# A change to a kernel

A Trainium2 kernel in raw Bass. Each change is traced through the code before it is run; then its result is given, and at the end why.

## The inputs

From the reference program:

~~~python
kernel_name = 'mk_xattn_ffn_d2_seqx_r8_c8e7ea'
~~~

The reference program's inputs, by name, type and shape:

~~~text
x: float32 [8, 128, 256]
ctx_2048: float32 [8, 128, 256]
L0_xattn_ssm_kernel: float32 [16, 256]
L0_xattn_D: float32 [16]
L0_ffn_Wr: float32 [256, 8]
L0_ffn_Wg: float32 [8, 256, 256]
L0_ffn_Wu: float32 [8, 256, 256]
L0_ffn_Wd: float32 [8, 256, 256]
L1_xattn_theta_w: float32 [64, 128]
L1_xattn_theta_b: float32 [64]
L1_xattn_phi_w: float32 [64, 128]
L1_xattn_phi_b: float32 [64]
L1_xattn_g_w: float32 [64, 128]
L1_xattn_g_b: float32 [64]
L1_xattn_ln_gamma: float32 [64, 256]
L1_xattn_ln_beta: float32 [64, 256]
L1_xattn_out_w: float32 [128, 64]
L1_xattn_out_b: float32 [128]
L1_ffn_gate_w: float32 [32, 256]
L1_ffn_w11: float32 [32, 128, 256]
L1_ffn_w33: float32 [32, 128, 256]
L1_ffn_w22: float32 [32, 256, 128]
L1_ffn_sw1: float32 [256, 256]
L1_ffn_sw2: float32 [256, 256]
L1_ffn_sw3: float32 [256, 256]
~~~

## The kernel

This version passes the check below. Parts that the changes do not touch are left out, as marked.

~~~python
from contextlib import ExitStack
import concourse.bass as bass
from concourse import mybir
P = 128
B, S, D = 8, 128, 256
TOK = B * S
KB = D // P
HALF = TOK // 2
HEADS, HD = 16, 8
PAIRS = HD * HD
KPAD = P - 1 + D + 1
UP_W = 2 * D
LAT = 64
E0, UNITS0 = 8, 16
E1, UNITS1 = 32, 34
GROUPS, GSIZE, TOPG, TOPK1 = 8, 4, 4, 6
ROUTE_SCALE = 2.5
SWIGLU_LIMIT = 7.0
EPS = 1e-5
TILES, TILE = (3, 2), (104, 112)
CHUNK = tuple(c * t for c, t in zip(TILES, TILE))
# ... lines 22 to 42 stand in the diff
    ACT = mybir.ActivationFunctionType
# ... lines 44 to 46 left out
        base = t[:]
        return bass.AP(base.tensor, base.offset + offset, [list(base.ap[0])] + [list(d) for d in dims])
    with ExitStack() as stack:
        def sb(name, shape, dt=f32):
            return stack.enter_context(nc.sbuf_tensor(name, shape, dt))
        def sem(name):
            return stack.enter_context(nc.semaphore(name))
        x_sb = sb("x_sb", [P, B, D])
        h_sb = sb("h_sb", [P, B, D])
        ctx_sb = sb("ctx_sb", [P, B, D])
        ident = sb("ident", [P, P])
# ... lines 58 to 70 left out
        up_raw = [sb(f"up_raw{i}", [P, UP_W]) for i in range(4)]
        down_raw = [sb(f"down_raw{i}", [P, D]) for i in range(4)]
        w_hi = [sb(f"w_hi{i}", [P, UP_W], f32r) for i in range(2)]
        w_lo = [sb(f"w_lo{i}", [P, UP_W], f32r) for i in range(2)]
        yT = sb("yT", [P, KB, TOK])
# ... lines 76 to 88 left out
        mask = sb("mask", [P, B, E1])
        rank = [sb(f"rank{i}", [P, B, 16 + E1]) for i in range(2)]
        nth = sb("nth", [P, B, E1])
        cum = [sb(f"cum{i}", [P, 4 + B, E1]) for i in range(2)]
        cend = [sb(f"cend{i}", [P, 16 + E1]) for i in range(2)]
        past = sb("past", [1, MAXC[1] + 2 - FIXED_CHUNKS[1], E1])
        before = sb("before", [P, P])
        ones = sb("ones", [P, P])
        slot_f = sb("slot_f", [P, B, E1])
        pick = [sb(f"pick{i}", [P, B, E1]) for i in range(2)]
        slot_k = sb("slot_k", [P, B])
        slot_i = sb("slot_i", [P, TOPK1, B], i32)
        chunk_no = sb("chunk_no", [1, MAXC[1] + 2])
        expert_f = sb("expert_f", [1, MAXC[1] + 2])
        extra_f = sb("extra_f", [1, MAXC[1] + 2])
        is_last = sb("is_last", [1, MAXC[1] + 2])
# ... lines 105 to 123 stand in the diff
        theta_b = sb("theta_b", [LAT, 1])
# ... lines 125 to 139 left out
        spread = sb("spread", [LAT, B])
        veps2 = sb("veps2", [LAT, B])
        rstd2 = sb("rstd2", [LAT, B])
        shift2 = sb("shift2", [LAT, B])
# ... lines 144 to 154 stand in the diff
        ctxr_sb = scoped("ctxr_sb", [P, KB, B, P])
# ... lines 156 to 166 left out
        up_copy = [scoped(f"up_copy{i}", [P, HALF]) for i in range(2)]
        silu_g = [scoped(f"silu_g{i}", [P, HALF]) for i in range(2)]
        hid = [scoped(f"hid{i}", [P, HALF]) for i in range(2)]
# ... lines 170 to 175 left out
        banks = stack.enter_context(nc.psum_tensor("banks", [P, 8 * 512], f32))
        bank = [banks[:, i * 512:(i + 1) * 512] for i in range(8)]
# ... lines 178 to 188 left out
        att_turned, q_copied = sem("att_turned"), sem("q_copied")
        kv_made, conv_done, prod_made, head_done = sem("kv_made"), sem("conv_done"), sem("prod_made"), sem("head_done")
        x_added = sem("x_added")
        hT_turned, hT_hi_made, hT_lo_made = sem("hT_turned"), sem("hT_hi_made"), sem("hT_lo_made")
        rw_hi_made, rw_split = sem("rw_hi_made"), sem("rw_split")
        lgT_done, lgT_copied, mask_made, ranked = sem("lgT_done"), sem("lgT_copied"), sem("mask_made"), sem("ranked")
        cum_made = sem("cum_made")
        nth_made, pool_step = sem("nth_made"), sem("pool_step")
        table_made, h_staged, slots_made = (sem(n) for n in ("table_made", "h_staged", "slots_made"))
        rows_sent = [sem(f"rows_sent{k}") for k in range(TOPK1)]
        s_u_copied = sem("s_u_copied")
        rows_init = sem("rows_init")
# ... lines 201 to 209 stand in the diff
                self.down_in = [sem(f"down_in{n}_{i}") for i in range(4)]
                self.rows_in = [sem(f"rows_in{n}_{i}") for i in range(4 // UPE[n])]
                self.sent = [sem(f"sent{n}_{i}") for i in range(4 // UPE[n])]
# ... lines 213 to 218 left out
        th_done, th_copied, ph_done, ph_copied, gx_done, gx_copied = (sem(n) for n in (
            "th_done", "th_copied", "ph_done", "ph_copied", "gx_done", "gx_copied"))
# ... lines 221 to 226 left out
        z_made, zg_made, zb_made, relu_made, w_done, ctx_added = (sem(n) for n in (
            "z_made", "zg_made", "zb_made", "relu_made", "w_done", "ctx_added"))
        out_done = sem("out_done")
        pre_in = sem("pre_in")
# ... lines 231 to 237 stand in the diff
        def chunk_of(n, i, r, ahead):
# ... lines 239 to 268 left out
        def wait_normed(eng, k, batches):
            eng.wait_ge(normed[1], 6 * k + min(batches, 4) + max(batches - 6, 0))
            if batches > 4:
# ... lines 272 to 286 stand in the diff
            if is_pre(n, c):
                return pre_in, 32 * PRES
# ... lines 289 to 296 left out
        PARTS = ((2, 4), (2, 2, 2, 2, 4, 4))
        def used(n, k):
            return sum(PARTS[0][:-1]) * n + sum(PARTS[n][:k])
# ... lines 300 to 306 stand in the diff
            sp.dma_start(skip_col[:], skip_d).then_inc(filt_in, 16)
            sp.dma_start(x_sb[:, 4:8], x_d[4:8].rearrange("b s d -> s b d")).then_inc(x_in[1], 16)
            sp.dma_start(ctxr_sb[:, 0], ctxr_d[0]).then_inc(ctxr_in, 16)
            sp.dma_start(ctxr_sb[:, 1], ctxr_d[1]).then_inc(ctxr_in, 16)
            sp.wait_ge(filt_summed, 1)
            sp.dma_start(filt_s, filt_row[:]).then_inc(filt_out, 16)
            sp.wait_ge(filt_out, 16)
            def load_toeplitz(h):
                src = bass.AP(filt_s.tensor, filt_s.offset + h * KPAD, [[1, P], [1, D]])
                sp.dma_start(toep[h % TOEPS][:], src).then_inc(toep_in[h % TOEPS], 16)
# ... lines 317 to 336 stand in the diff
                f, upe = ffns[n], UPE[n]
                if n == 1:
# ... lines 339 to 359 stand in the diff
                    if isinstance(i, int):
                        c = chunk_of(n, i, r, 0)[0]
                        return c, c + ahead, c + ahead
                    if last:
                        t = r // upe
# ... lines 365 to 376 stand in the diff
                    sp.dma_start(dst, src).then_inc(done, 16)
                for r in range(4):
                    load(up_raw[r][:], of_unit(up_d, r // upe, r % upe), f.up_in[r])
                for r in range(2 * n, 4):
                    load(down_raw[r][:], of_unit(down_d, r // upe, r % upe), f.down_in[r])
                for c in range(2 // upe):
# ... lines 383 to 389 stand in the diff
                def step(i, r, first, last):
# ... lines 391 to 443 left out
        def _(pool):
# ... lines 445 to 476 left out
            nc.gpsimd.affine_select(out=before[:], in_=ones[:], compare_op=ALU.is_gt, fill=0.0, base=0,
                                    pattern=[[1, P]], channel_multiplier=-1)
# ... lines 479 to 509 stand in the diff
                while far < ne:
                    pool.wait_ge(pool_step, pool_count[0])
                    nc.gpsimd.tensor_tensor(rank[1 - at][:, :, 16:16 + ne], rank[at][:, :, 16:16 + ne],
                                            rank[at][:, :, 16 - far:16 - far + ne], ALU.add).then_inc(pool_step, 1)
# ... lines 514 to 522 stand in the diff
                        if k == 0:
# ... lines 524 to 530 stand in the diff
                        return
# ... lines 532 to 538 left out
                    for t in range(TILES[n]):
                        nc.gpsimd.indirect_dma_start(
                            out=y_s[n], out_offset=bass.IndirectOffsetOnAxis(ap=place[slot][0:TILE[n], t:t + 1], axis=0),
                            in_=y_sb[slot][0:TILE[n], t, :], in_offset=None, bounds_check=TOPK[n] * TOK - 1,
                            oob_is_err=False).then_inc(f.sent[slot], 16)
                def step(i, r, first, last):
                    if not (first and r == 0):
                        send(i, r, -1)
# ... lines 547 to 552 stand in the diff
                    nc.gpsimd.tensor_tensor(x_sb[:], x_sb[:], ctx_sb[:], ALU.add).then_inc(ctx_added, 1)
# ... lines 554 to 575 left out
        def _(act):
# ... lines 577 to 589 left out
            def load_table(func, place):
                nc.scalar.activation(idle[:, place:place + 1], ident[0:1, 0:1], func)
# ... lines 592 to 597 left out
            for c in range(4):
                act.wait_ge(att_turned, c + 1)
                for blk in range(KB):
                    src = bank[c][:].rearrange("p (b k h i) -> p k b h i", b=2, k=KB, i=HD)[:, blk]
# ... lines 602 to 615 stand in the diff
                    act.wait_ge(hT_turned, 4 * n + c + 1)
                    half, k = c // 2, c % 2
# ... lines 618 to 626 left out
                else:
# ... lines 628 to 656 stand in the diff
                        act.wait_ge(f.xT_turned, c + 1)
                        par = cslot % 2
# ... lines 659 to 691 left out
                turns = run_steps(act, n, step)
# ... lines 693 to 698 stand in the diff
                    nc.scalar.activation(thT[0:LAT, 2 * c:2 * c + 2].rearrange("p b t -> p (b t)"), bank[c][0:LAT, :],
# ... lines 700 to 747 left out
        def _(dve):
            count = [0]
            def link(ins):
                count[0] += 1
                ins.then_inc(dve_step, 1)
                dve.wait_ge(dve_step, count[0])
# ... lines 754 to 789 left out
            def add_banks(turned, wait, first_bank, added=0):
                for c in range(4):
                    dve.wait_ge(turned, wait + c)
                    dst = x_sb[:, 2 * c:2 * c + 2].rearrange("p b d -> p (b d)")
                    ins = nc.vector.tensor_tensor(dst, dst, bank[first_bank + c][:], ALU.add)
                    ins.then_inc(x_added, 1)
                    if added:
                        statistics(c, added)
                        norm_step(1, c)
# ... lines 799 to 827 left out
            for h in range(HEADS):
# ... lines 829 to 837 stand in the diff
                    if far < 4:
                        link(ins)
                ins.then_inc(cum_made, 1)
            for n in range(2):
# ... lines 842 to 871 left out
                else:
# ... lines 873 to 913 left out
# ... lines 914 to 920 stand in the diff
                within = bank[7][:, 0:B * ne].rearrange("p (b e) -> p b e", e=ne)
# ... lines 922 to 930 left out
                link(nc.vector.scalar_tensor_tensor(out=jump[:, 0:ne], in0=before_e, scalar=float(CHUNK[n]),
                                                    in1=jump_row[n][:], op0=ALU.mult, op1=ALU.add))
# ... lines 933 to 939 stand in the diff
                    ahead, per_turn, added = 2 // UPE[n], PER_TURN[n], float(ADDED[n])
# ... lines 941 to 969 left out
                    link(nc.vector.scalar_tensor_tensor(out=experts_i[n][:, 0:count], in0=extra[:, ahead:],
                                                        scalar=float(ne), in1=expert[:, 0:count], op0=ALU.mult,
# ... lines 972 to 1005 stand in the diff
                        dve.wait_ge(f.x_hi_made, c + 1)
                        par = cslot % 2
# ... lines 1008 to 1017 left out
                    nc.vector.tensor_tensor(w_lo[slot % 2][:], up_home(n, c, slot), w_hi[slot % 2][:].bitcast(f32),
# ... lines 1019 to 1024 stand in the diff
# ... lines 1025 to 1044 left out
                for k in range(TOPK[n]):
                    parts = PARTS[n][k]
                    w = B // parts
                    for i in range(parts):
                        dve.wait_ge(y_in_done[k % 3][i], y_loaded(n, k, i))
# ... lines 1050 to 1055 stand in the diff
                        if n == 0 and k == last_k:
# ... lines 1057 to 1146 left out
        def _(pe):
# ... lines 1148 to 1177 left out
            def three_passes(out, w, xs, start, stop):
                (wh, wl), (xh, xl) = w, xs
                nc.tensor.matmul(out, wh, xh, start=start, stop=False)
                nc.tensor.matmul(out, wh, xl, start=False, stop=False)
                return nc.tensor.matmul(out, wl, xh, start=False, stop=stop)
            for n in range(2):
# ... lines 1184 to 1202 left out
                for b in range(B):
                    if b % 4 == 0:
                        pe.wait_ge(lgT_copied, 2 * n + b // 4 + 1)
                    last = nc.tensor.transpose(bank[6][:, b * 2 * ne:(b + 1) * 2 * ne],
# ... lines 1207 to 1257 stand in the diff
                        return
# ... lines 1259 to 1281 left out
                def down(i, r, ahead):
# ... lines 1283 to 1290 left out
                    for t in range(TILES[n]):
                        last = nc.tensor.matmul(y_home(n, cslot % 2, t),
                                                hid[slot % 2][:, t * TILE[n]:(t + 1) * TILE[n]], down_home(n, c, slot),
                                                start=first_unit and t % 2 == 0, stop=last_unit and t in (1, TILES[n] - 1),
                                                skip_group_check=True)
                    last.then_inc(f.down_done, 1)
# ... lines 1297 to 1302 stand in the diff
                    if first_unit and not (isinstance(c, int) and c < back):
                        pe.wait_ge(f.x_split, c - back + 1)
                    turn_rows(i, r, 2)
                def step(i, r, first, last):
                    if first:
                        if n == 0 and r == 2:
# ... lines 1309 to 1314 stand in the diff
                        ahead_of(r, lambda t: turn_later(i, t))
# ... lines 1316 to 1322 left out
                if n == 1:
# ... lines 1324 to 1330 stand in the diff
                        .then_inc(th_done, 1)
# ... lines 1332 to 1418 left out
    def halves(w):
        return w.reshape(-1, D, KB, P).transpose(0, 2, 1, 3).reshape(-1, D, P)
# ... lines 1421 to 1444 left out
    ins = [nc.dram_tensor(f"in_{k}", a.shape, mybir.dt.from_np(a.dtype), kind="ExternalInput").ap()
           for k, a in arrays.items()]
# ... lines 1447 to 1453 left out
~~~

## The check

Each version is built for the chip and then run in the instruction-level simulator with its race detector on. The run must end, and the outputs must be finite and agree with the reference within bounds. A version can fail by a data race, a semaphore race, a deadlock, NaN or inf, wrong values, a read of memory that it has not written, or a refusal by the build. The simulator fills memory that was never written with NaN and refuses most reads of bytes that still belong to an earlier tile. The race detector takes semaphore waits and drains, with what follows from them, as order. Queue order serves between TensorE's matmuls and transposes, except in the row-tile case below; on another engine it does not order a compute instruction's write after an earlier compute instruction's read, whatever the distance. It also counts as data races, when nothing orders them, two engines on one PSUM bank and 32-partition quadrant, reads included; two matmuls from different row tiles of one tiling mode into one bank and quadrant; and two Pool instructions in which different Q7 cores both read or both write the same 16 partitions, the cores being counted from each operand's start partition. A wait on an engine's compute instruction covers its earlier compute instructions. Most reads of SBUF or PSUM bytes last written under another tensor's name are refused, padding included.

## Change 1, to the kernel above

~~~diff
--- before.py
+++ after.py
@@ -22,21 +22,37 @@
 TOPK = (2, TOPK1)
 EXPERTS = (E0, E1)
 UPE = (2, 1)
-MAXC = tuple(-(-(TOK * k // c + e) * u // 4) * 4 // u for k, e, u, c in zip(TOPK, EXPERTS, UPE, CHUNK))
+DENSE = (2, 4)
+SPARSE = tuple(e - d for e, d in zip(EXPERTS, DENSE))
+MAXC = tuple(-(-(TOK * k // c + e) * u // 4) * 4 // u for k, e, u, c in zip(TOPK, SPARSE, UPE, CHUNK))
 ROW0 = (0, MAXC[0] * CHUNK[0])
 PER_TURN = tuple(4 // u for u in UPE)
-ADDED = tuple(e - t for e, t in zip(EXPERTS, PER_TURN))
-PRE = ((0, 0), (11, 23))
+ADDED = tuple(e - t for e, t in zip(SPARSE, PER_TURN))
+PRE = ((0, 0), (11, 11 + 4))
 PRES = PRE[1][1] - PRE[1][0]
 FIXED_CHUNKS = tuple(a - t for a, t in zip(ADDED, PER_TURN))
 BUFS = 3
-EARLY, INIT1 = 24, 12
+EARLY, INIT1 = 24, 8
 TOEPS = 4
 ROW = D + 4
 NOWHERE = 1 << 24
+OUTSIDE = 1 << 22
 LOWEST = -3.0e38
 TAKEN = 9.0
 PAD = -5.0
+UNITS, HALVES, SUMS = [], [], []
+for n in range(2):
+    units, halves, sums = [], [], []
+    for e in ([] if n == 0 else [None]) + list(range(DENSE[n])):
+        parts = 2 if e is None or n == 0 else 1
+        for half in range(2):
+            halves += [(len(units) + p, half, len(sums), p == 0, p == parts - 1) for p in range(parts)]
+            sums.append((e, half))
+        units += [(e, p) for p in range(parts)]
+    UNITS.append(units)
+    HALVES.append(halves)
+    SUMS.append(sums)
+SHARED = 2
 def build(nc, x_d, ctx_d, ctxr_d, filt_d, skip_d, wr_d, up0_d, down0_d, theta_d, theta_b_d, phi_d, phi_b_d, g_d, g_b_d,
           gamma_d, beta_d, outw_d, outb_d, gate_d, up1_d, down1_d, out_d, filt_s, rows_s, y0_s, y1_s):
     f32, f32r, i32 = mybir.dt.float32, mybir.dt.float32r, mybir.dt.int32
@@ -105,19 +121,22 @@
         ends_f = sb("ends_f", [1, E1])
         last_f = sb("last_f", [1, 1])
         shift_f = sb("shift_f", [1, 1])
-        main_row = [sb(f"main_row{i}", [P, e]) for i, e in enumerate(EXPERTS)]
-        jump_row = [sb(f"jump_row{i}", [P, e]) for i, e in enumerate(EXPERTS)]
+        main_row = [sb(f"main_row{i}", [P, e]) for i, e in enumerate(SPARSE)]
+        jump_row = [sb(f"jump_row{i}", [P, e]) for i, e in enumerate(SPARSE)]
         jump = sb("jump", [P, E1])
-        ids = sb("ids", [P, TOPK1 - BUFS, B], i32)
+        ids = sb("ids", [P, TOPK1, B])
+        missing = sb("missing", [P, B])
         experts_i = [sb(f"experts_i{i}", [1, MAXC[1]], i32) for i in range(2)]
         more_f = sb("more_f", [1, 1])
         more_i = [sb(f"more_i{i}", [1, 1], i32) for i in range(2)]
         staged = sb("staged", [P, B, BUFS, ROW])
-        pre_own = sb("pre_own", [P, PRES - 4, 3 * D])
+        dense_hi = [sb(f"dense_hi{i}", [P, UP_W], f32r) for i in range(4)]
+        dense_lo = [sb(f"dense_lo{i}", [P, UP_W], f32r) for i in range(4)]
+        dense_down = [sb(f"dense_down{i}", [P, D]) for i in range(4)]
         empty = sb("empty", [P, ROW])
         yT_rows = yT[:].rearrange("p k t -> p (k t)").rearrange("p (b d) -> p b d", d=D)
         y_in = [h_sb[:], yT_rows] + [staged[:, :, k, 0:D] for k in range(BUFS)]\
-            + [pre_own[:].rearrange("p e w -> p (e w)")[:, 0:B * D].rearrange("p (b d) -> p b d", d=D)]
+            + [ctx_sb[:]]
         theta_sb = sb("theta_sb", [P, LAT])
         phi_sb = sb("phi_sb", [P, LAT])
         gw_sb = sb("gw_sb", [P, LAT])
@@ -144,11 +163,9 @@
         avg = sb("avg", [LAT, LAT])
         thT = sb("thT", [P, B, D])
         def pre_home(e):
-            own, e = PRES - 4, e - PRE[1][0]
-            if e < own:
-                return pre_own[:, e]
-            flat = (ctx_sb, thT)[(e - own) // 2][:].rearrange("p b d -> p (b d)")
-            return flat[:, (e - own) % 2 * 3 * D:((e - own) % 2 + 1) * 3 * D]
+            e = e - PRE[1][0]
+            flat = (ctx_sb, thT)[e // 2][:].rearrange("p b d -> p (b d)")
+            return flat[:, e % 2 * 3 * D:(e % 2 + 1) * 3 * D]
         scope = stack.enter_context(ExitStack())
         def scoped(name, shape, dt=f32):
             return scope.enter_context(nc.sbuf_tensor(name, shape, dt))
@@ -201,9 +218,10 @@
         logits_done, act_gate_in, act_gate_out = sem("logits_done"), sem("act_gate_in"), sem("act_gate_out")
         y_in_done = [[sem(f"y_in_done{k}_{i}") for i in range(4 if k else 2)] for k in range(3)]
         y_in_used = sem("y_in_used")
-        s_up_in, s_w_hi, s_w_split, s_g_done, s_u_done, s_silu, s_hid, s_down, yT_copied, y_turned = (sem(n) for n in (
-            "s_up_in", "s_w_hi", "s_w_split", "s_g_done", "s_u_done", "s_silu", "s_hid", "s_down", "yT_copied",
-            "y_turned"))
+        s_up_in, s_w_hi, s_w_split, s_g_done, s_u_done, s_silu, s_hid, s_down, dense_in, sum_added = (
+            sem(n) for n in (
+                "s_up_in", "s_w_hi", "s_w_split", "s_g_done", "s_u_done", "s_silu", "s_hid", "s_down", "dense_in",
+                "sum_added"))
         class Ffn:
             def __init__(self, n):
                 self.up_in = [sem(f"up_in{n}_{i}") for i in range(4)]
@@ -231,7 +249,7 @@
         block = stack.enter_context(nc.Block())
         up_d, down_d, y_s = [up0_d, up1_d], [down0_d, down1_d], [y0_s, y1_s]
         MAXT = [MAXC[n] * UPE[n] // 4 for n in range(2)]
-        MINT = [EXPERTS[n] * UPE[n] // 4 for n in range(2)]
+        MINT = [SPARSE[n] * UPE[n] // 4 for n in range(2)]
         FIXED = [MINT[n] - 2 for n in range(2)]
         def step_slot(i, r, ahead):
             return (r + ahead) % 4, i + (r + ahead) // 4
@@ -272,15 +290,30 @@
                 eng.wait_ge(normed[0], 2 * k + min(batches - 4, 2))
         def gate_up(n, r):
             if n == 0:
-                return bank[2 * r], bank[2 * r + 1]
-            return bank[r][:, 0:CHUNK[1]], bank[r][:, CHUNK[1]:2 * CHUNK[1]]
+                return bank[4 - 2 * r], bank[5 - 2 * r]
+            return bank[4 + r][:, 0:CHUNK[1]], bank[4 + r][:, CHUNK[1]:2 * CHUNK[1]]
         def turned(n, par):
             if n == 0:
-                return banks[:, 4 * 512:6 * 512].rearrange("p (k c) -> p k c", k=KB)[:, :, 0:CHUNK[0]]
-            return bank[2 + par][:, 0:KB * CHUNK[1]].rearrange("p (k c) -> p k c", k=KB)
+                return banks[:, 6 * 512:8 * 512].rearrange("p (k c) -> p k c", k=KB)[:, :, 0:CHUNK[0]]
+            return bank[6 + par][:, 0:KB * CHUNK[1]].rearrange("p (k c) -> p k c", k=KB)
         def y_home(n, par, t):
-            first = 6 * 512 if n == 0 else (4 + par) * 512
+            first = par * 512 * n
             return banks[0:TILE[n], first + t * D:first + (t + 1) * D]
+        def count_of(table, n):
+            return sum(len(t) for t in table[:n])
+        def raw_home(n, u):
+            if n == 1 and u >= SHARED:
+                return up_raw[2 + u % 2][:]
+            return up_raw[u][:]
+        def split_home(n, u):
+            if n == 1 and u < SHARED:
+                return w_hi[u][:], w_lo[u][:]
+            return dense_hi[u - SHARED * n][:], dense_lo[u - SHARED * n][:]
+        def sum_down(n, u):
+            return down_raw[u][:] if n == 1 and u < SHARED else dense_down[u - SHARED * n][:]
+        def sum_home(half, b):
+            first = half * 1024 + b * D
+            return banks[:, first:first + D]
         def is_pre(n, c):
             return isinstance(c, int) and PRE[n][0] <= c < PRE[n][1]
         def weights_in(f, n, kind, c, slot, filled):
@@ -300,7 +333,7 @@
         def y_loaded(n, k, i):
             return 16 * sum(1 for m in range(n + 1) for j in range(k % 3, (k if m == n else TOPK[m] - 1) + 1, 3)
                             if i < PARTS[m][j])
-        X_ATT0, X_FFN0, X_ATT1, X_END = 4, 8, 12, 20
+        X_ATT0, X_FFN0, X_ATT1, X_END = 4, 8, 12, 16
         @block.sync
         def _(sp):
             sp.dma_start(filt_row[:], filt_d).then_inc(filt_in, 16)
@@ -317,20 +350,36 @@
             for h in range(TOEPS):
                 load_toeplitz(h)
             sp.dma_start(ctx_sb[:], ctx_d.rearrange("b s d -> s b d")).then_inc(ctx_in, 16)
+            def load_dense(n, units):
+                for u in units:
+                    e, part = UNITS[n][u]
+                    second = n == 1 and u >= SHARED + 2
+                    sp.dma_start(raw_home(n, u), (up0_d, up1_d)[n][e * UPE[n] + part])                        .then_inc(s_up_in if second else dense_in, 16)
+            def load_dense_down(n):
+                for u, (e, part) in enumerate(UNITS[n]):
+                    if e is not None:
+                        sp.dma_start(sum_down(n, u), (down0_d, down1_d)[n][e * UPE[n] + part]).then_inc(dense_in, 16)
+            def zero_y(n):
+                for k in range(min(DENSE[n], TOPK[n])):
+                    sp.dma_start((y0_s, y1_s)[n][k * TOK:(k + 1) * TOK].rearrange("(b p) d -> p b d", p=P),
+                                 empty[:, 0:D].unsqueeze(1).to_broadcast([P, B, D])).then_inc(rows_init, 16)
+            load_dense(0, range(len(UNITS[0])))
+            load_dense_down(0)
             chunk_rows = [rows_s[ROW0[n]:ROW0[n] + MAXC[n] * CHUNK[n]] for n in range(2)]
             rows_v = [chunk_rows[n].rearrange("(c p) w -> p c w", p=TILE[n]) for n in range(2)]
             def empty_rows(n, chunk, count):
                 sp.dma_start(rows_v[n][:, chunk * TILES[n]:(chunk + count) * TILES[n]],
                              empty[0:TILE[n]].unsqueeze(1).to_broadcast([TILE[n], count * TILES[n], ROW]))\
                     .then_inc(rows_init, 16)
-            INIT = MAXC[0] // (HEADS // 2 - 1)
             sp.wait_ge(pool_made, EMPTY_MADE)
             for i in range(1, HEADS // 2):
                 for h in (2 * i + TOEPS - 2, 2 * i + TOEPS - 1):
                     if h < HEADS:
                         sp.wait_ge(conv_done, h - TOEPS + 1)
                         load_toeplitz(h)
-                empty_rows(0, (i - 1) * INIT, INIT)
+                if 2 * i <= MAXC[0]:
+                    empty_rows(0, 2 * i - 2, 2)
+            zero_y(0)
             for c in range(0, EARLY, INIT1):
                 empty_rows(1, c, INIT1)
             for n in range(2):
@@ -339,21 +388,27 @@
                     for u in range(2):
                         sp.dma_start(up_raw[u][:], up1_d[E1 + u]).then_inc(s_up_in, 16)
                         sp.dma_start(down_raw[u][:], down1_d[E1 + u]).then_inc(s_up_in, 16)
+                    sp.wait_ge(s_down, len(HALVES[0]))
+                    load_dense(1, range(SHARED, len(UNITS[1]))[0:2])
+                    load_dense_down(1)
+                    zero_y(1)
                     for c in range(EARLY, MAXC[1], INIT1):
                         empty_rows(1, c, INIT1)
+                    if DENSE[1]:
+                        sp.wait_ge(s_w_split, len(UNITS[0]) + SHARED + 2)
+                        load_dense(1, range(SHARED + 2, len(UNITS[1])))
                     for e in range(*PRE[1]):
                         if e == PRE[1][1] - 4:
                             sp.wait_ge(ctx_added, 1)
                             sp.wait_ge(th_done, 4)
                         if e == PRE[1][1] - 2:
                             sp.wait_ge(sc_done, B)
-                        sp.dma_start(pre_home(e)[:, 0:UP_W], up1_d[e]).then_inc(pre_in, 16)
-                        sp.dma_start(pre_home(e)[:, UP_W:UP_W + D], down1_d[e]).then_inc(pre_in, 16)
+                        sp.dma_start(pre_home(e)[:, 0:UP_W], up1_d[DENSE[1] + e]).then_inc(pre_in, 16)
+                        sp.dma_start(pre_home(e)[:, UP_W:UP_W + D], down1_d[DENSE[1] + e]).then_inc(pre_in, 16)
                 def wait_sent(c):
                     k = min(c, TOPK[n] - 1)
                     sp.wait_ge(rows_sent[k], 16 * B * (2 if n == 1 and k < TOPK[0] else 1))
-                if n == 1:
-                    sp.wait_ge(s_w_split, 2)
+                sp.wait_ge(s_w_split, count_of(UNITS, n + 1))
                 rows = chunk_rows[n].rearrange("(c t p) w -> c p t w", t=TILES[n], p=TILE[n])
                 def units(i, r, last):
                     ahead = 2 // upe
@@ -365,12 +420,13 @@
                         return ADDED[n] + t, ADDED[n] + t + ahead, MAXC[n] - PER_TURN[n] + t + ahead
                     c = chunk_of(n, i, r, 0)[0]
                     code = sp.value_load(experts_i[n][0:1, bass.ds(c - FIXED_CHUNKS[n], 1)], min_val=0,
-                                         max_val=MAXC[n] * EXPERTS[n] ** 2 - 1)
-                    return code % EXPERTS[n], (code // EXPERTS[n]) % EXPERTS[n], code // EXPERTS[n] ** 2
+                                         max_val=MAXC[n] * SPARSE[n] ** 2 - 1)
+                    return code % SPARSE[n], (code // SPARSE[n]) % SPARSE[n], code // SPARSE[n] ** 2
                 def of_unit(w, e, part):
+                    first = DENSE[n] * upe + part
                     if isinstance(e, int):
-                        return w[n][e * upe + part]
-                    return w[n][bass.ds(e * upe + part, 1)].squeeze(0)
+                        return w[n][e * upe + first]
+                    return w[n][bass.ds(e * upe + first, 1)].squeeze(0)
                 def rows_of(c):
                     return rows[c] if isinstance(c, int) else rows[bass.ds(c, 1)].squeeze(0)
                 def load(dst, src, done):
@@ -383,7 +439,7 @@
                     wait_sent(c)
                     load(rowbuf[c][0:TILE[n], 0:TILES[n]], rows_of(c), f.rows_in[c])
                 if n == 1:
-                    sp.wait_ge(s_down, 4)
+                    sp.wait_ge(s_down, len(HALVES[0]) + 2 * SHARED)
                     for r in range(2):
                         load(down_raw[r][:], of_unit(down_d, r, 0), f.down_in[r])
                 held = [None]
@@ -479,31 +535,34 @@
             nc.gpsimd.iota(chunk_no[:], pattern=[[1, MAXC[1] + 2]], base=0, channel_multiplier=0,
                            allow_small_or_imprecise_dtypes=True)
             for n in range(2):
-                c, first, last, add = CHUNK[n], ADDED[n], MAXC[n] - PER_TURN[n], EXPERTS[n] - PER_TURN[n]
+                c, first, last, add = CHUNK[n], ADDED[n], MAXC[n] - PER_TURN[n], SPARSE[n] - PER_TURN[n]
                 for table, step, base, base_last in ((main_row[n], c, 0, last * c),
                                                      (jump_row[n], -c, (first - 1) * c, (first - 1 - last) * c)):
                     nc.gpsimd.iota(table[:, 0:add], pattern=[[step, add]], base=base, channel_multiplier=0,
                                    allow_small_or_imprecise_dtypes=True)
-                    nc.gpsimd.iota(table[:, add:EXPERTS[n]], pattern=[[step, PER_TURN[n]]], base=base_last,
+                    nc.gpsimd.iota(table[:, add:SPARSE[n]], pattern=[[step, PER_TURN[n]]], base=base_last,
                                    channel_multiplier=0, allow_small_or_imprecise_dtypes=True)
-            nc.gpsimd.iota(ids[:], pattern=[[TOK, TOPK1 - BUFS], [P, B]], base=BUFS * TOK, channel_multiplier=1)
-            nc.gpsimd.iota(staged[:, :, :, D + 1].bitcast(i32), pattern=[[P, B], [TOK, BUFS]], base=0,
-                           channel_multiplier=1)
+            nc.gpsimd.iota(ids[:], pattern=[[TOK, TOPK1], [P, B]], base=0, channel_multiplier=1,
+                           allow_small_or_imprecise_dtypes=True)
             nc.gpsimd.memset(staged[:, :, :, D + 2:ROW], 0.0)
             nc.gpsimd.memset(avg[:], 1.0 / LAT).then_inc(pool_made, 1)
+            def split_units(n):
+                first = count_of(UNITS, n)
+                for u in range(len(UNITS[n])):
+                    high, low = split_home(n, u)
+                    pool.wait_ge(s_w_hi, first + u + 1)
+                    nc.gpsimd.tensor_tensor(low, raw_home(n, u), high.bitcast(f32), ALU.subtract)\
+                        .then_inc(s_w_split, 1)
             pool_count = [0]
             pool.wait_ge(dve_consts, 1)
             for n in range(2):
                 f = ffns[n]
-                if n == 1:
-                    for u in range(2):
-                        pool.wait_ge(s_w_hi, u + 1)
-                        nc.gpsimd.tensor_tensor(w_lo[u][:], up_raw[u][:], w_hi[u][:].bitcast(f32), ALU.subtract)\
-                            .then_inc(s_w_split, 1)
                 power(1 if n == 0 else 3)
-                ne = EXPERTS[n]
+                if n == 0:
+                    split_units(0)
+                ne = SPARSE[n]
                 pool.wait_ge(mask_made, n + 1)
-                src, far = mask[:, :, 0:ne], 1
+                src, far = mask[:, :, DENSE[n]:EXPERTS[n]], 1
                 nc.gpsimd.tensor_copy(rank[0][:, :, 16:16 + ne], src).then_inc(pool_step, 1)
                 pool_count[0] += 1
                 at = 0
@@ -514,9 +573,11 @@
                     pool_count[0] += 1
                     at, far = 1 - at, 2 * far
                 pool.wait_ge(pool_step, pool_count[0])
-                nc.gpsimd.tensor_tensor(nth[:, :, 0:ne], rank[at][:, :, 16:16 + ne], src, ALU.mult)\
-                    .then_inc(nth_made, 1)
-                pool.wait_ge(rows_init, 16 * (HEADS // 2 - 1 + (EARLY, MAXC[1])[n] // INIT1))
+                nc.gpsimd.tensor_tensor(nth[:, :, 0:ne], rank[at][:, :, 16:16 + ne], src, ALU.mult)
+                nc.gpsimd.tensor_scalar(missing[:], rank[at][:, :, 16 + ne - 1], -float(TOK), float(TOPK[n] * TOK),
+                                        ALU.mult, ALU.add).then_inc(nth_made, 1)
+                zeroed = sum(min(d, k) for d, k in zip(DENSE[:n + 1], TOPK))
+                pool.wait_ge(rows_init, 16 * (MAXC[0] // 2 + (EARLY, MAXC[1])[n] // INIT1 + zeroed))
                 for k in range(TOPK[n]):
                     pool.wait_ge(slots_made, n * TOPK[0] + k + 1)
                     for b in range(B):
@@ -524,7 +585,8 @@
                             pool.wait_ge(h_staged, n * B + b + 1)
                         nc.gpsimd.indirect_dma_start(
                             out=rows_s, out_offset=bass.IndirectOffsetOnAxis(ap=slot_i[:, k, b:b + 1], axis=0),
-                            in_=staged[:, b, k % BUFS, :], in_offset=None).then_inc(rows_sent[k], 16)
+                            in_=staged[:, b, k % BUFS, :], in_offset=None,
+                            bounds_check=ROW0[1] + MAXC[1] * CHUNK[1] - 1, oob_is_err=False).then_inc(rows_sent[k], 16)
                 def send(i, r, ahead):
                     c, _, last_unit, slot, _ = chunk_of(n, i, r, ahead)
                     if not last_unit:
@@ -547,6 +609,7 @@
                 turns = run_steps(pool, n, step)
                 send(turns, 0, -1)
                 if n == 0:
+                    split_units(1)
                     power(2)
                     wait_normed(pool, 2, B)
                     pool.wait_ge(ctx_in, 16)
@@ -602,14 +665,22 @@
                     dst = qT[:, :, blk].rearrange("p h (b i) -> p b h i", i=HD)[:, 2 * c:2 * c + 2]
                     last = nc.scalar.activation(dst, src, ACT.Copy)
                 last.then_inc(q_copied, 1)
+            def high_units(n):
+                if n == 1:
+                    act.wait_ge(s_up_in, 64)
+                for u in range(len(UNITS[n])):
+                    if u == SHARED * n:
+                        act.wait_ge(dense_in, 16 * (2 * len(UNITS[0]) + (DENSE[1] + min(DENSE[1], 2)) * n))
+                    if n == 1 and u == SHARED + 2:
+                        act.wait_ge(s_up_in, 32 * SHARED + 16 * (DENSE[1] - 2))
+                    nc.scalar.activation(split_home(n, u)[0], raw_home(n, u), ACT.Copy).then_inc(s_w_hi, 1)
             for n in range(2):
                 f, ne = ffns[n], EXPERTS[n]
                 ahead_of = prepared(n)
+                if n == 0:
+                    act.wait_ge(att_turned, 8)
+                    high_units(0)
                 load_table((ACT.Exp, ACT.Sigmoid)[n], 2 * n)
-                if n == 1:
-                    act.wait_ge(s_up_in, 64)
-                    for u in range(2):
-                        nc.scalar.activation(w_hi[u][:], up_raw[u][:], ACT.Copy).then_inc(s_w_hi, 1)
                 for c in range(4):
                     if c % 2 == 0:
                         normalise_group(1 if n == 0 else 3, c // 2)
@@ -628,29 +699,25 @@
                     act.wait_ge(act_gate_in, 2)
                     nc.scalar.activation(score[:, :, 0:E1], score[:, :, 0:E1], ACT.Sigmoid).then_inc(act_gate_out, 1)
                 def shared_silu(q):
-                    act.wait_ge(s_g_done, q + 1)
+                    done = count_of(HALVES, n) + q
+                    act.wait_ge(s_g_done, done + 1)
                     if q >= 2:
-                        act.wait_ge(s_hid, q - 1)
+                        act.wait_ge(s_hid, done - 1)
                     nc.scalar.activation(silu_g[q % 2][:], bank[4][:], ACT.Silu).then_inc(s_silu, 1)
-                    act.wait_ge(s_u_done, q + 1)
+                    act.wait_ge(s_u_done, done + 1)
                     nc.scalar.activation(up_copy[q % 2][:], bank[5][:], ACT.Copy).then_inc(s_u_copied, 1)
+                if n == 0:
+                    load_table(ACT.Silu, 1)
+                spread = (4, 2)[n]
                 for b in range(B):
-                    if n == 1 and b % 2 == 0 and b < 4:
-                        shared_silu(b // 2)
+                    if b % spread == 0 and b // spread < min(2, len(HALVES[n])):
+                        shared_silu(b // spread)
                     copies = min(TOPK[n], BUFS)
                     nc.scalar.activation(staged[:, b, 0:copies, 0:D],
                                          h_sb[:, b].unsqueeze(1).to_broadcast([P, copies, D]), ACT.Copy)\
                         .then_inc(h_staged, 1)
-                if n == 0:
-                    load_table(ACT.Silu, 1)
-                if n == 1:
-                    shared_silu(2)
-                    shared_silu(3)
-                    for c in range(4):
-                        act.wait_ge(s_down, 4)
-                        half, k = c % 2, c // 2
-                        nc.scalar.activation(yT[:, k, half * HALF:(half + 1) * HALF], bank[c][:], ACT.Copy)\
-                            .then_inc(yT_copied, 1)
+                for q in range(2, len(HALVES[n])):
+                    shared_silu(q)
                 def high_parts(i, r, ahead):
                     c, first_unit, _, cslot, _ = chunk_of(n, i, r, ahead)
                     if first_unit:
@@ -693,6 +760,7 @@
                 take_y(turns, 0, -1)
                 if n == 1:
                     continue
+                high_units(1)
                 act.wait_ge(par_in, 160)
                 for c in range(4):
                     act.wait_ge(th_done, c + 1)
@@ -829,9 +897,9 @@
                 head(h)
             add_banks(att_turned, 4 + 1, 0, X_ATT0)
             def sum_over_blocks(n):
-                ne = EXPERTS[n]
+                ne = SPARSE[n]
                 dve.wait_ge(mask_made, n + 1)
-                link(nc.vector.tensor_copy(cum[0][:, 4:4 + B, 0:ne], mask[:, :, 0:ne]))
+                link(nc.vector.tensor_copy(cum[0][:, 4:4 + B, 0:ne], mask[:, :, DENSE[n]:EXPERTS[n]]))
                 for at, far in ((0, 1), (1, 2), (0, 4)):
                     ins = nc.vector.tensor_tensor(cum[1 - at][:, 4:4 + B, 0:ne], cum[at][:, 4:4 + B, 0:ne],
                                                   cum[at][:, 4 - far:4 - far + B, 0:ne], ALU.add)
@@ -914,7 +982,7 @@
                     link(nc.vector.scalar_tensor_tensor(out=g[:], in0=g[:], scalar=ROUTE_SCALE,
                                                         in1=grec[:].unsqueeze(2).to_broadcast([P, B, E1]),
                                                         op0=ALU.mult, op1=ALU.mult))
-                ne = EXPERTS[n]
+                ne = SPARSE[n]
                 dve.wait_ge(mask_made, n + 1)
                 dve.wait_ge(ranked, n + 1)
                 dve.wait_ge(pool_made, POOL_CONSTS)
@@ -933,7 +1001,8 @@
                 link(nc.vector.scalar_tensor_tensor(out=sf, in0=within, scalar=float(CHUNK[n]),
                                                     in1=jump[:, 0:ne].unsqueeze(1).to_broadcast([P, B, ne]),
                                                     op0=ALU.is_ge, op1=ALU.mult))
-                link(nc.vector.tensor_tensor(sf, sf, within, ALU.add))
+                link(nc.vector.scalar_tensor_tensor(out=sf, in0=sf, scalar=-float(OUTSIDE), in1=within, op0=ALU.add,
+                                                    op1=ALU.add))
                 link(nc.vector.tensor_tensor(sf, sf, main_row[n][:].unsqueeze(1).to_broadcast([P, B, ne]), ALU.add))
                 dve.wait_ge(nth_made, n + 1)
                 def chunk_table():
@@ -972,34 +1041,66 @@
                                                         op1=ALU.add))
                     nc.vector.tensor_copy(more_i[n][:], more_f[:]).then_inc(table_made, 1)
                 def shared_hid(q):
-                    dve.wait_ge(s_u_copied, q + 1)
+                    done = count_of(HALVES, n) + q
+                    dve.wait_ge(s_u_copied, done + 1)
                     if q >= 2:
-                        dve.wait_ge(s_down, q - 1)
-                    nc.vector.tensor_tensor(hid[q % 2][:], silu_g[q % 2][:], up_copy[q % 2][:], ALU.mult)\
-                        .then_inc(s_hid, 1)
+                        dve.wait_ge(s_down, done - 1)
+                    if n == 0:
+                        ins = nc.vector.scalar_tensor_tensor(out=hid[q % 2][:], in0=silu_g[q % 2][:], scalar=SWIGLU_LIMIT,
+                                                             in1=up_copy[q % 2][:], op0=ALU.min, op1=ALU.mult)
+                    else:
+                        ins = nc.vector.tensor_tensor(hid[q % 2][:], silu_g[q % 2][:], up_copy[q % 2][:], ALU.mult)
+                    ins.then_inc(s_hid, 1)
+                def add_sum(q):
+                    _, half, i, _, last_part = HALVES[n][q]
+                    if not last_part:
+                        return
+                    expert, done = SUMS[n][i][0], count_of(SUMS, n) + i
+                    dve.wait_ge(s_down, count_of(HALVES, n) + q + 1)
+                    if i >= 2:
+                        dve.wait_ge(sum_added, done - 1)
+                    if expert is None:
+                        for b in range(0, 4, 2):
+                            dst = x_sb[:, 4 * half + b:4 * half + b + 2].rearrange("p b d -> p (b d)")
+                            last = nc.vector.tensor_tensor(dst, dst, bank[2 * half + b // 2][:], ALU.add)
+                    else:
+                        for b in range(4):
+                            dst = x_sb[:, 4 * half + b]
+                            last = nc.vector.scalar_tensor_tensor(
+                                out=dst, in0=sum_home(half, b), scalar=g[:, 4 * half + b, expert:expert + 1], in1=dst,
+                                op0=ALU.mult, op1=ALU.add)
+                    last.then_inc(sum_added, 1)
+                def halves(first, end):
+                    for q in range(first, min(end, len(HALVES[n]))):
+                        shared_hid(q)
+                        if q >= 2:
+                            add_sum(q - 2)
+                gs = g[:, :, DENSE[n]:EXPERTS[n]]
+                copies = min(TOPK[n], BUFS)
+                link(nc.vector.tensor_tensor(staged[:, :, 0:copies, D + 1].bitcast(i32),
+                                             ids[:, 0:copies].rearrange("p k b -> p b k"),
+                                             missing[:].unsqueeze(2).to_broadcast([P, B, copies]), ALU.add))
+                after = ((0, 2), (0, 2, 3, 6, 8, 10))[n]
                 for k in range(TOPK[n]):
+                    if k:
+                        halves(after[k - 1], after[k])
                     if k == 1:
-                        if n == 1:
-                            shared_hid(0)
-                            shared_hid(1)
                         chunk_table()
-                    if k in (3, 4):
-                        shared_hid(k - 1)
                     if k >= BUFS:
                         dve.wait_ge(rows_sent[k - BUFS], 16 * B * (2 if k - BUFS < TOPK[0] else 1))
-                        link(nc.vector.tensor_copy(staged[:, :, k - BUFS, D + 1].bitcast(i32), ids[:, k - BUFS]))
-                    for values, buf in ((sf, pick[0]), (g[:], pick[1])):
+                        link(nc.vector.tensor_tensor(staged[:, :, k - BUFS, D + 1].bitcast(i32), ids[:, k], missing[:],
+                                                     ALU.add))
+                    for values, buf in ((sf, pick[0]), (gs, pick[1])):
                         pk = buf[:, :, 0:ne]
                         link(nc.vector.scalar_tensor_tensor(out=pk, in0=nth[:, :, 0:ne], scalar=float(k + 1),
                                                             in1=values, op0=ALU.is_equal, op1=ALU.mult))
                         if values is sf:
                             link(nc.vector.tensor_reduce(slot_k[:], pk, AX.X, ALU.add))
-                            link(nc.vector.tensor_scalar(slot_i[:, k, :], slot_k[:], float(ROW0[n]), None,
+                            link(nc.vector.tensor_scalar(slot_i[:, k, :], slot_k[:], float(ROW0[n] + OUTSIDE), None,
                                                          ALU.add))
                         else:
                             nc.vector.tensor_reduce(staged[:, :, k % BUFS, D], pk, AX.X, ALU.add).then_inc(slots_made, 1)
-                if n == 1:
-                    add_banks(y_turned, 1, 4)
+                halves(after[-1], len(HALVES[n]))
                 def low_parts(i, r, ahead):
                     c, first_unit, _, cslot, _ = chunk_of(n, i, r, ahead)
                     if first_unit:
@@ -1019,6 +1120,8 @@
                                             ALU.subtract).then_inc(f.w_split, 1)
                 low_parts(0, 0, 0)
                 low_parts(0, 1, 0)
+                for q in range(max(len(HALVES[n]) - 2, 0), len(HALVES[n])):
+                    add_sum(q)
                 def step(i, r, first, last):
                     s = 4 * i + r
                     _, _, last_unit, cslot, filled = chunk_of(n, i, r, 0)
@@ -1050,6 +1153,8 @@
                         if k:
                             of_before = PARTS[n][k - 1]
                             dve.wait_ge(y_in_used, used(n, k - 1) + i * of_before // parts + 1)
+                        elif i == 0 and SUMS[n]:
+                            dve.wait_ge(sum_added, count_of(SUMS, n + 1))
                         part = x_sb[:, w * i:w * i + w]
                         nc.vector.tensor_tensor(part, part, y_in[k][:, w * i:w * i + w], ALU.add)\
                             .then_inc(x_added if k == last_k else y_in_used, 1)
@@ -1207,51 +1312,44 @@
                                                up_copy[b // 4][0:2 * ne, (b % 4) * P:(b % 4 + 1) * P], ident[0:2 * ne, 0:2 * ne])
                 last.then_inc(logits_done, 1)
                 def shared_up(q):
-                    u, half = q // 2, q % 2
-                    pe.wait_ge(s_w_split, u + 1)
+                    unit, half, _, _, _ = HALVES[n][q]
+                    done = count_of(HALVES, n) + q
+                    pe.wait_ge(s_w_split, count_of(UNITS, n) + unit + 1)
+                    high, low = split_home(n, unit)
                     cols = slice(half * HALF, (half + 1) * HALF)
-                    for m, done in enumerate((s_g_done, s_u_done)):
+                    for m, signal in enumerate((s_g_done, s_u_done)):
                         if q:
-                            pe.wait_ge((s_silu, s_u_copied)[m], q)
+                            pe.wait_ge((s_silu, s_u_copied)[m], done)
                         for k in range(KB):
                             wc = slice((m * KB + k) * P, (m * KB + k + 1) * P)
-                            last = three_passes(bank[4 + m][:], (w_hi[u][:, wc], w_lo[u][:, wc]),
+                            last = three_passes(bank[4 + m][:], (high[:, wc], low[:, wc]),
                                                 (hT_hi[:, k, cols], hT_lo[:, k, cols]), k == 0, k == KB - 1)
-                        last.then_inc(done, 1)
+                        last.then_inc(signal, 1)
                 def shared_down(q):
-                    u, half = q // 2, q % 2
-                    pe.wait_ge(s_hid, q + 1)
-                    for k in range(KB):
-                        last = nc.tensor.matmul(bank[2 * k + half][:], down_raw[u][:, k * P:(k + 1) * P],
-                                                hid[q % 2][:], start=(u == 0), stop=(u == 1))
+                    unit, half, i, first_part, last_part = HALVES[n][q]
+                    pe.wait_ge(s_hid, count_of(HALVES, n) + q + 1)
+                    if i >= 2 and first_part:
+                        pe.wait_ge(sum_added, count_of(SUMS, n) + i - 1)
+                    for b in range(4):
+                        last = nc.tensor.matmul(sum_home(half, b), hid[q % 2][:, b * P:(b + 1) * P], sum_down(n, unit),
+                                                start=first_part and b % 2 == 0, stop=last_part and b % 2 == 1,
+                                                skip_group_check=True)
                     last.then_inc(s_down, 1)
-                if n == 1:
-                    pe.wait_ge(lgT_copied, 4)
+                pe.wait_ge(lgT_copied, 2 * n + 2)
+                if HALVES[n]:
                     shared_up(0)
-                    shared_up(1)
                 pe.wait_ge(mask_made, n + 1)
                 pe.wait_ge(pool_made, POOL_CONSTS)
-                mk = mask[:, :, 0:ne]
+                ne = SPARSE[n]
+                mk = mask[:, :, DENSE[n]:EXPERTS[n]]
                 nc.tensor.matmul(bank[7][:, 0:B * ne], before[:], mk, start=True, stop=False, skip_group_check=True)
                 pe.wait_ge(cum_made, n + 1)
                 nc.tensor.matmul(bank[7][:, 0:(B + 1) * ne], ones[:], cum[1][:, 3:4 + B, 0:ne], start=False,
                                  stop=True, skip_group_check=True).then_inc(ranked, 1)
-                if n == 1:
-                    shared_down(0)
-                    shared_up(2)
-                    shared_down(1)
-                    shared_up(3)
-                    shared_down(2)
-                    shared_down(3)
-                    pe.wait_ge(yT_copied, 4)
-                    for b in range(B):
-                        for k in range(KB):
-                            col = (b % 2) * D + k * P
-                            last = nc.tensor.transpose(bank[4 + b // 2][:, col:col + P],
-                                                       yT[:, k, b * P:(b + 1) * P], ident[:])
-                        if b % 2:
-                            last.then_inc(y_turned, 1)
-                    pe.wait_ge(x_added, X_ATT1 + 4)
+                for q in range(1, len(HALVES[n])):
+                    shared_up(q)
+                    if q < len(HALVES[n]) - 1:
+                        shared_down(q - 1)
                 def turn_rows(i, r, ahead):
                     c, first_unit, _, slot, filled = chunk_of(n, i, r, ahead)
                     if not first_unit:
@@ -1297,6 +1395,10 @@
                 turn_rows(0, 0, 0)
                 if upe == 1:
                     turn_rows(0, 1, 0)
+                for q in range(max(len(HALVES[n]) - 2, 0), len(HALVES[n])):
+                    shared_down(q)
+                pe.wait_ge(s_silu, count_of(HALVES, n + 1))
+                pe.wait_ge(s_u_copied, count_of(HALVES, n + 1))
                 def turn_later(i, r):
                     c, first_unit, _, _, _ = chunk_of(n, i, r, 2)
                     back = (1, 2)[n]
@@ -1309,6 +1411,8 @@
                             down(i, r, -1)
                             up(i, r, first)
                         else:
+                            if r == 1 and SUMS[n]:
+                                pe.wait_ge(sum_added, count_of(SUMS, n + 1))
                             up(i, r, first)
                             if r:
                                 down(i, r, -1)
@@ -1324,7 +1428,7 @@
                     continue
                 pe.wait_ge(par_in, 160)
                 pe.wait_ge(ctx_in, 16)
-                pe.wait_ge(f.hid_made, 4 * turns)
+                pe.wait_ge(f.y_made, turns * (4 // upe))
                 for c in range(4):
                     nc.tensor.matmul(bank[c][0:LAT, :], theta_sb[:],
                                      ctx_sb[:, 2 * c:2 * c + 2].rearrange("p b t -> p (b t)"), start=True, stop=True)\
~~~

### Trace

1. Hunks in order.
 - Constants: DENSE=(2,4), SPARSE=(6,28); MAXC, ADDED, PRE, INIT1, OUTSIDE; UNITS/HALVES/SUMS tables.
 - Buffers: `ids` becomes fp32, `missing`, `dense_hi/lo/down` (4 each) are added, `pre_own` goes, and `y_in[5]` becomes `ctx_sb`.
 - Banks: `gate_up` moves to banks 4-5 and 2-3 (n=0) or 4,5 (n=1); `turned` to 6-7; `y_home` to 0-1.
 - SP: dense loads, `zero_y`, new init counts, `of_unit` offset.
 - Pool: `split_units`, `missing`, bounds-checked scatter.
 - ACT: `high_units`, `shared_silu` for both n.
 - DVE: `shared_hid`, `add_sum`, `staged` ids through `missing`, OUTSIDE.
 - PE: `shared_up`/`shared_down` for both n, new waits.

2. Constants. CHUNK=(312,224). TOK=1024. n=0: 2048//312=6, +6=12, *2=24, /4=6, *4=24, /2: MAXC[0]=12. n=1: 6144//224=27, +28=55, rounded up to 56. ADDED=(4,24), PER_TURN=(2,4), FIXED_CHUNKS=(2,20). PRE[1]=(11,15), PRES=4, below 20. MINT=(3,7), FIXED=(1,5), so FIXED chunks are 2 and 20, which matches.

3. Tables. n=0: e=0,1 with parts=2. Units (0,0),(0,1),(1,0),(1,1): 4 units. HALVES: each expert has 2 halves × 2 parts = 8 entries; SUMS 4. n=1: None (2 parts) plus 4 experts of 1 part: 6 units; HALVES 4+8=12; SUMS 10. The loop variables `n`, `e`, `half` at module level do not disturb `build`. The comprehension `enumerate(SPARSE)` is fine.

4. Init counts. `if 2 * i <= MAXC[0]` holds for i=1..6 of 1..7, giving 6 = MAXC[0]//2 and covering chunks 0..11. EARLY: range(0,24,8) is 3 = 24//8. Later range(24,56,8) is 4, total 7 = 56//8. `zeroed` is 2 for n=0 and 2+4=6 for n=1, which matches `zero_y`. Pool's n=0 wait is 16*(6+3+2)=176. SP issues those eleven before any later n=1 init. The later n=1 increments sit behind `sp.wait_ge(s_down, 8)`. Could they reach `rows_init` while Pool still waits for 176? s_down 8 needs s_hid 8. The last DVE halves for n=0 come after `halves(after[0]=0, after[1]=2)`, while `halves(after[-1],8)` follows the k=1 slot picks, which need `nth_made`. Pool increments `nth_made` before the 176 wait, and the dve k loop for n=0 does not wait on Pool's scatters (k<BUFS). PE's `shared_down(6)`, `(7)` come after `turn_rows(0,0,0)`, which needs rows loaded, hence rows_sent, hence Pool past 176. So order closes this one.

5. Space. `pre_own` in the earlier form was (12-4)*768*4 = 24576 bytes. The new dense tiles are 4*2048*2+4*1024 = 20480, `missing` 32, `ids` grows 96; main/jump rows shrink. Net is a reduction. `y_in[5]` used `pre_own[...][0:B*D]`; now `ctx_sb`, [P,8,256], the same shape.

6. PRE homes. e-11 in 0..3; ctx_sb holds two of 768 within 2048, thT two. PRE[1][1]-4=11 is the first e, so `ctx_added` and `th_done` 4 are waited at e=11, and `sc_done` at 13. Is `y_in[5]` = ctx_sb loaded after chunks 11,12 have been consumed? y_in for k=5 in n=1 is read after all turns' sends, whose loader lines are left out. All FFN outputs must be sent before this y read, and those sends follow the down matmuls on chunks 11 and 12.

7. SP dense loads. raw_home(0,u)=up_raw[u]; s_w_split waits `count_of(UNITS,1)`=4 before `load(up_raw[r])`. Good for w_hi reads as well: Pool's split waits s_w_hi. For n=1: shared units sit in up_raw[0],[1] (s_up_in 4×16=64). `load_dense(1, range(2,6)[0:2])` loads units 2,3 into up_raw[2],[3] with dense_in; units 4,5 again go to up_raw[2],[3] after s_w_split ≥ 4+2+2=8, the count after unit 3. Unit 3's split is the eighth, so both raw reads are finished (ACT's read precedes via s_w_hi). The n=0 routed loop's final use of up_raw[2],[3] precedes the n=1 block; the wait between is in partly unseen lines, since the old code waited there for up_raw[0],[1] only.

8. That wait: the code before `sp.dma_start(up_raw[u][:], up1_d[E1+u])` is hidden by "lines 337-338" shown as `if n == 1:` and the omitted line 339. The omitted line probably waits on n=0 splits, and its extent is unknown. No finding can rest there.

9. dense_in counts. n=0: 4 up + 4 down = 8 → 16*2*4=128. n=1: (4+min(4,2))*16 = 96 more: two ups plus four downs. Matches `load_dense(...)[0:2]` and `load_dense_down(1)` (e not None: 4). s_up_in: 64, then +32 = 32*2+16*2=96. Matches. Are the second s_up_in increments ordered behind the 64 wait? They need s_w_split 8, which needs ACT past 64. Likewise dense_in's n=1 increments need s_down 8, past ACT's 128 wait.

10. dense_hi/lo reuse. Unit u of n=1 writes dense_hi[u-2] on ACT. Readers of n=0 are Pool's split and, behind `s_w_split`, matmuls in `shared_up`, finished by s_g_done/s_u_done 8; ACT's `shared_silu` waits for both up to 8 before. Pool writes dense_lo after s_w_hi, likewise implied. dense_down reuse waits s_down 8. sum_down for n=1 shared units is down_raw[u], and down_raw[0],[1] get reloaded after s_down ≥ 8+4=12: the four shared halves are the first 4 of HALVES[1]. Good.

11. Does SP's wait for s_down 12 deadlock in n=1? PE's loop issues shared_down(q-1) for q=1..10, so shared_down 0..9, before routing. DVE's halves for n=1: after=(0,2,3,6,8,10), at k=1 (0..1), k=2 (2), k=3 (3..5), k=4 (6,7), k=5 (8,9), finally 10,11. shared_down(3) needs hid 3, at k=3, which needs rows_sent only at its own `k>=BUFS` wait afterward. shared_hid(q) waits s_down done-1 = q-2's down. Fine. ACT's shared_silu(2..) come after h_staged.

12. PE loop and bank reuse. shared_up(1) waits s_silu ≥ done = 1 past and rewrites bank 4. `if q` with q=0 for n=1: banks 4,5 were used by n=0's routed path; the ordering is through later phases and `lgT_copied`. For n=0 q=0: banks 4,5 held attention output or lgT; `pe.wait_ge(lgT_copied, 2)` was added. lgT bank is omitted. PE's q=2 needs hid? Down(1) needs s_hid 2 → silu 2. ACT q=2 waits s_hid 1. No cycle: up(3), down(2), with up(3) needing silu(2) needing hid(0).

13. PE sum banks. sum_home(half,b): first=half*1024+b*256, banks 0-3. `start` at b even clears the bank for b, b+1; the second column block overwrites on clear bits, and part 2 accumulates. i≥2 waits sum_added i-1, the same half's sum two back. Interleaving of halves: half 0's parts p=0,1 are consecutive in HALVES, so one group at a time per bank. Before n=0's first shared_down, banks 0-3 must be free of the `add_banks(att_turned, 5, 0, X_ATT0)` reads; shared_down(0) waits s_hid, made by DVE after add_banks. lgT and hT turn banks are omitted, but their copies are waited on by hT and lgT counts.

14. Routed banks against dense sums. n=0 routed: gate_up(0,0)=banks 4,5, gate_up(0,1)=banks 2,3; y_home=0,1; turned 6,7. Turned bank 7 against `within` bank 7: turn_rows needs rows sent, after slots_made. The last two shared_downs (6,7) run after turn_rows(0,0,0). Then PE waits s_silu and s_u_copied for banks 4,5. The first `up(i,0)` writes banks 4,5; at r==1 `sum_added` full is waited before bank 2-3 up and before `down(i,0)` in banks 0-1. For n=1, up r=0,1 use banks 4,5 and down uses bank 0,1 at `down(i,r,-1)`; r=1 again waits. For `first`-branch `down(i,r,-1)` then `up`: that branch is `if n == 0 and r == 2`, later than r=1. Closed by `pe.wait_ge(sum_added, count_of(SUMS, n + 1))`.

15. DVE order for the last two. `low_parts(0,0,0)`, `(0,1,0)` precede add_sum(6),(7). low_parts waits f.x_hi_made, from turn_rows, from rows_sent, from Pool; up-splits by ACT. PE: turn_rows(0,0,0) then shared_down(6): needs hid 6,7, issued in `halves(after[-1], 8)` earlier. hid 7 needs s_down 6 (index 5), issued in the loop. For n=0, q<7 gives shared_down(0..5). Good. For n=1 hid 11 needs s_down 10 indices 0..9: given. silu(7) waits s_hid 6. up(7) needs silu(6). Good.

16. ACT's silu_g/up_copy reuse: shared_silu(q≥2) waits s_hid q-1, guarding silu_g[q%2]. up_copy at q=0 is also the lgT source for PE transposes into bank 6; shared_silu(0) writes after s_g_done, whose matmuls follow the transposes on PE. Good.

17. Missing and OUTSIDE. sf: (is_ge*jump)+... then -2^22 + within + main; pick gives that or 0; slot + ROW0+OUTSIDE. Picked: exact row. Unpicked: 2^22+ROW0, beyond bounds, dropped. Integers stay below 2^24. Ids = k*TOK+token + missing, missing = (TOPK - count)*1024: sparse rank k goes to row k+missing in y, so rows 0..missing-1 keep zeros from `zero_y`. Consistent with count≥TOPK-DENSE; min(4,6)=4 zeroed and at least two sparse picks.

18. `missing` is written by Pool with nth_made and read by DVE after `dve.wait_ge(nth_made, n+1)`. Pool's n=1 write against DVE's n=0 reads: n=1 follows mask_made. The Pool reads of `rank[at]` follow the `pool_step` wait. Staged id writes: in n=1 staged bufs were y_in of n=0 or scattered in n=0; DVE's write at column D+1 follows the Pool scatter of n=0 through the chain, mask_made 2 after x_added. int32 output of an fp32 add is a conversion. ids was iota'd before `pool_made`.

19. `g` for n=0 in add_sum scales by dense columns; is g zero for unselected experts? The old pick used nth equality and normalised g; the mask multiplication is in an omitted stretch. The printed `g*grec` needs a sum over selected values, consistent with masked g.

20. x_sb. add_sum changes x_sb in place by DVE with `sum_added` waits at i≥2 (`done-1`). Add_sum against preceding x_sb writers/readers: `normalise_group` reads by ACT (h_sb made) complete earlier. X_END drops from 20 to 16 since four add_banks increments vanish: consistent. For n=0, y step k=0 waits sum_added 4; n=1 14.

21. PE `pe.wait_ge(f.y_made, turns*(4//upe))` replaces hid_made; bank 0-3 theta outputs overwrite y_home banks 0-1, and y_made covers ACT copying them; bank 2-3 gate_up reads precede y. y_made counts per chunk: 4//2=2 per turn; runtime `turns` as before. The final take_y runs before this, so it is reachable.

22. Pool `split_units(1)` waits s_w_hi 5..10 after `send(turns)`. ACT's high_units(1) comes after take_y and before theta copies; SP issues loads in n=1 before PRE loads, whose `ctx_added` wait lies after the s_w_split 8 wait: Pool splits 5..8 first, then 9,10 need SP's second loads, then ctx_added. No cycle. w_hi[0..1] by ACT: n=0 routed matmuls complete by y_made.

23. Weighing: every printed count, bank and reuse closes. The riskiest new access is the dense sums in banks 0-3 beside the routed up in banks 2-3, closed by `pe.wait_ge(sum_added, count_of(SUMS, n + 1))`. The residual risk is the omitted wait ahead of reloading up_raw[2],[3]. The forecast is a pass.

Verdict before the run: it passes the check (chance of passing: 66 in 100).

### Result

The version passed the check. It also gave the right result on a Trainium2 chip.

## Why change 1 passed

A near version failed with a data race:

~~~text
PsumBankConflict: PSUM bank conflict (core 0): Activation READ(banks) and the earlier PE WRITE(banks) both use PSUM bank 0, partitions 0-31, and nothing orders them: the earlier instruction is PE instruction #459 and engine Activation is only synchronized with PE instructions through #458.
Prior Instruction I-4372 :  PE Matmult wait:S[hid_made0]>=R[PE_tmp_4362] out=[dt.float32@banks_set:[[4096, 64], [1, 512]]] in=[dt.float32@ctx_sb_set:[[2048, 128], [1, 512]], dt.float32@theta_sb_set:[[64, 128], [1, 64]]] start_tensor_calc=True stop_tensor_calc=True tile_size=(128, 64) tile_position=(0, 0)  update:S[th_done]++1
[cut]
~~~

From that version to this one:

~~~diff
--- before.py
+++ after.py
@@ -1429,5 +1429,5 @@
                 pe.wait_ge(par_in, 160)
                 pe.wait_ge(ctx_in, 16)
-                pe.wait_ge(f.hid_made, 4 * turns)
+                pe.wait_ge(f.y_made, turns * (4 // upe))
                 for c in range(4):
                     nc.tensor.matmul(bank[c][0:LAT, :], theta_sb[:],
~~~

The easiest place to break is the reuse of bank 0 after the n=0 routed turns. The change moves `y_home` for n=0: `first = par * 512 * n` is 0, and three tiles of 256 columns fill columns 0 to 767, banks 0 and 1. Before, `6 * 512` put them in banks 6 and 7. The theta matmuls then write `bank[c][0:LAT, :]` for c = 0..3, so bank 0 still holds routed results that ACT must read (`take_y(turns, 0, -1)`).

The old `pe.wait_ge(f.hid_made, 4 * turns)` fitted the old layout, where gate and up sat in banks 0 to 3. The hidden product comes before the down matmul and the copy of its result, so that wait orders nothing against the copy. The near version kept it: its message shows PE #459, waiting on `hid_made0` and updating `th_done`, and an Activation read of bank 0, partitions 0-31, synchronized only through #458. The read is likely `take_y`'s copy, since the theta copy waits on `th_done`.

`pe.wait_ge(f.y_made, turns * (4 // upe))` closes it, two counts per turn; the instruction that raises `y_made` is left out. The rule, two engines on one bank and quadrant, comes from the message and the PSUM page.

The trace in hindsight. The deciding step is 21: it sees that "theta outputs overwrite y_home banks 0-1" and closes this with `y_made`, which the near run bears out. Its "covers ACT copying" rests on a left-out increment.

Step 8 is false: it speaks of "the omitted line 339". Nothing is omitted there: `if n == 1:` is followed directly by the printed `for u in range(2):`. Step 7's "the old code waited there" falls with it: no wait stands between those lines, so any such order lies in the left-out end of SP's n=0 turns.

Step 18 is wrong that the staged buffers "were y_in of n=0": with `TOPK[0]` = 2 that pass reads only `y_in[0]` and `y_in[1]`, which are `h_sb` and `yT_rows`. It scatters staged buffers 0 and 1 and leaves buffer 2 alone.

Steps 6, 13 and 19 also lean on left-out lines: the y loads, the lgT and hT banks, the masking of `g`. The pass settles those doubts for the check. The separate chip run settles only its right result.

To carry over. When a change moves a PSUM result to other banks, look up each later matmul that writes those banks and check that its wait covers the last reader of what now sits there, not the reader that the old layout had.
